# Placement of the key/value projection matmuls among the local-attention value matmuls on TensorE

A Trainium2 kernel in raw Bass, reviewed for correctness before it was run.

## The reference

~~~python
import numpy as np
import jax
import jax.numpy as jnp
def _softmax(x, axis=-1):
    return jax.nn.softmax(x, axis=axis)
def _gelu(x):
    return jax.nn.gelu(x, approximate=True)
def _silu(x):
    return jax.nn.silu(x)
def _sigmoid(x):
    return jax.nn.sigmoid(x)
def _layernorm(x, axis=-1, eps=1e-05):
    m = jnp.mean(x, axis=axis, keepdims=True)
    v = jnp.var(x, axis=axis, keepdims=True)
    return (x - m) / jnp.sqrt(v + eps)
def _scatter_add(tgt, idx, src, axis=0):
    return tgt.at[idx].add(src)
def _segment_sum(src, seg, n):
    return jax.ops.segment_sum(src, seg, n)
kernel_name = 'mk_decoder_preln_d1_seqx_r8_44514e'
def setup_inputs(seed: int=0):
    np.random.seed(seed)
    _w = jnp.asarray
    def _rec_inputs():
        import jax
        import jax.numpy as jnp
        _rk = jax.random.key(seed)
        x = -0.0005207 + 1.001 * jax.random.normal(jax.random.fold_in(_rk, 1), (4, 256, 128), jnp.float32)
        _lenS = 256 - jax.random.randint(jax.random.fold_in(_rk, 7), (4,), 0, max(1, 256 // 4) + 1, jnp.int32)
        _lenS2 = 512 - jax.random.randint(jax.random.fold_in(_rk, 8), (4,), 0, max(1, 512 // 4) + 1, jnp.int32)
        _ctx_1024P = jax.random.normal(jax.random.fold_in(_rk, 11), (4, 16, 128), jnp.float32)
        _ctx_1024c = jax.random.dirichlet(jax.random.fold_in(_rk, 511), 0.3 * jnp.ones((16,), jnp.float32), (4, 512))
        _ctx_1024t = jnp.einsum('bsk,bkd->bsd', _ctx_1024c, _ctx_1024P)
        _ctx_1024t = _ctx_1024t * jax.lax.rsqrt(jnp.mean(jnp.square(_ctx_1024t)) + 1e-12) * 0.953939
        ctx_1024 = -1.52775e-05 + 0.999936 * (_ctx_1024t + 0.3 * jax.random.normal(jax.random.fold_in(_rk, 611), (4, 512, 128), jnp.float32))
        return (x, ctx_1024)
    x, ctx_1024 = _rec_inputs()
    def _L0_attn_setup():
        import math
        import jax, jax.numpy as jnp
        import numpy as np
        HID = 128
        H = 8
        D = HID // H
        CHUNK = 12
        PAST = 13 - 1
        FUT = 0
        CTX = CHUNK + PAST + FUT
        SOFTCAP = 50.0
        Q_SCALE = D ** (-0.5) / math.log(2)
        K_SCALE = math.log(1.0 + math.e) / math.log(2)
        def _extract_block_context(x, num_blocks):
            xp = jnp.pad(x, ((0, 0), (PAST, FUT + CHUNK - 1), (0, 0), (0, 0)))
            idx = jnp.arange(num_blocks)[:, None] * CHUNK + jnp.arange(CTX)[None, :]
            return xp[:, idx]
        def _rel_shift(x):
            B, Hh, nb, bs, pos_len = x.shape
            x = jnp.pad(x, ((0, 0), (0, 0), (0, 0), (0, 0), (0, CTX + 1 - pos_len)))
            x = x.reshape(B, Hh, nb, bs * (CTX + 1))[..., :bs * CTX]
            return x.reshape(B, Hh, nb, bs, CTX)
        key = jax.random.key(seed)
        ks = jax.random.split(key, 8)
        B, S = (4, 768)
        P = CTX + 1
        std = HID ** (-0.5)
        return {'hidden_states': jax.random.normal(ks[0], (B, S, HID), jnp.float32), 'position_embeddings': jax.random.normal(ks[1], (P, HID), jnp.float32), 'Wq': jax.random.normal(ks[2], (HID, HID), jnp.float32) * std, 'Wk': jax.random.normal(ks[3], (HID, HID), jnp.float32) * std, 'Wv': jax.random.normal(ks[4], (HID, HID), jnp.float32) * std, 'Wpost': jax.random.normal(ks[5], (HID, HID), jnp.float32) * std, 'Wrel': jax.random.normal(ks[6], (HID, HID), jnp.float32) * std, 'per_dim_scale': jnp.zeros((D,), jnp.float32)}
    _L0_attn_all = _L0_attn_setup()
    _L0_attn_in = {k: v for k, v in _L0_attn_all.items() if k in ('position_embeddings', 'Wq', 'Wk', 'Wv', 'Wpost', 'Wrel', 'per_dim_scale')}
    del _L0_attn_all
    def _L0_xattn_setup():
        import jax, jax.numpy as jnp
        import numpy as np
        DIM = 128
        HEADS = 16
        DHEAD = 64
        INNER = HEADS * DHEAD
        EPS = 1e-05
        def layer_norm(x, g, b):
            mu = jnp.mean(x, axis=-1, keepdims=True)
            var = jnp.mean(jnp.square(x - mu), axis=-1, keepdims=True)
            return (x - mu) * jax.lax.rsqrt(var + EPS) * g + b
        def apply_rope(x, cos, sin):
            d2 = x.shape[-1] // 2
            x1, x2 = (x[..., :d2], x[..., d2:])
            return jnp.concatenate([x1 * cos - x2 * sin, x2 * cos + x1 * sin], axis=-1)
        key = jax.random.key(seed)
        ks = jax.random.split(key, 10)
        B, N, S = (8, 32, 512)
        latents = jax.random.normal(ks[0], (B, N, DIM), dtype=jnp.float32)
        context = jax.random.normal(ks[1], (B, S, DIM), dtype=jnp.float32)
        cos = jax.random.uniform(ks[2], (S, DHEAD // 2), dtype=jnp.float32)
        sin = jax.random.uniform(ks[3], (S, DHEAD // 2), dtype=jnp.float32)
        init = lambda k, shp, fan_in: jax.random.normal(k, shp, dtype=jnp.float32) / np.sqrt(fan_in)
        return {'latents': latents, 'context': context, 'cos': cos, 'sin': sin, 'ln_lat_g': jnp.ones((DIM,), jnp.float32), 'ln_lat_b': jnp.zeros((DIM,), jnp.float32), 'ln_ctx_g': jnp.ones((DIM,), jnp.float32), 'ln_ctx_b': jnp.zeros((DIM,), jnp.float32), 'Wq': init(ks[4], (DIM, INNER), DIM), 'Wkv': init(ks[5], (DIM, 2 * INNER), DIM), 'Wo': init(ks[6], (INNER, DIM), INNER), 'bo': jnp.zeros((DIM,), jnp.float32)}
    _L0_xattn_all = _L0_xattn_setup()
    _L0_xattn_in = {k: v for k, v in _L0_xattn_all.items() if k in ('cos', 'sin', 'ln_lat_g', 'ln_lat_b', 'ln_ctx_g', 'ln_ctx_b', 'Wq', 'Wkv', 'Wo', 'bo')}
    del _L0_xattn_all
    def _L0_ffn_setup():
        import jax, jax.numpy as jnp
        import numpy as np
        K = 3
        TAU = 1.0
        EPS = 1e-08
        def _route_dense(z, k, tau):
            topi = jax.lax.top_k(z, k)[1]
            topv = jnp.take_along_axis(z, topi, axis=1)
            w = jax.nn.softmax(topv / (tau + EPS), axis=1)
            N, L = z.shape
            dw = jnp.zeros((N, L), z.dtype)
            dw = dw.at[jnp.arange(N)[:, None], topi].add(w)
            return dw
        def _apply_mixture(x, dw, W):
            y = jnp.zeros((x.shape[0], W.shape[1]), x.dtype)
            for e in range(W.shape[0]):
                y = y + x @ W[e].T * dw[:, e:e + 1]
            return y
        key = jax.random.key(seed)
        ks = jax.random.split(key, 8)
        B, T, D_in, H, D_out, L, d_addr = (4, 256, 128, 512, 128, 12, 64)
        def unitize(U):
            U = U - U.mean(axis=1, keepdims=True)
            return U / (jnp.linalg.norm(U, axis=1, keepdims=True) + EPS)
        x = jax.random.normal(ks[0], (B, T, D_in), jnp.float32)
        P_w = jax.random.normal(ks[1], (d_addr, D_in), jnp.float32) / np.sqrt(D_in)
        U1 = unitize(jax.random.normal(ks[2], (L, d_addr), jnp.float32))
        U2 = unitize(jax.random.normal(ks[3], (L, d_addr), jnp.float32))
        U3 = unitize(jax.random.normal(ks[4], (L, d_addr), jnp.float32))
        W1 = jax.random.normal(ks[5], (L, H, D_in), jnp.float32)
        W1 = W1 / jnp.linalg.norm(W1.reshape(L, -1), axis=1)[:, None, None]
        W2 = jax.random.normal(ks[6], (L, D_out, H), jnp.float32)
        W2 = W2 / jnp.linalg.norm(W2.reshape(L, -1), axis=1)[:, None, None]
        b2 = jax.random.normal(ks[7], (L, D_out), jnp.float32)
        b2 = b2 / jnp.linalg.norm(b2, axis=1, keepdims=True)
        return {'x': x, 'P_w': P_w, 'U1': U1, 'U2': U2, 'U3': U3, 'W1': W1, 'W2': W2, 'b2': b2}
    _L0_ffn_all = _L0_ffn_setup()
    _L0_ffn_in = {k: v for k, v in _L0_ffn_all.items() if k in ('P_w', 'U1', 'U2', 'U3', 'W1', 'W2', 'b2')}
    del _L0_ffn_all
    return {'x': x, 'ctx_1024': ctx_1024, 'L0_attn_position_embeddings': _L0_attn_in['position_embeddings'], 'L0_attn_Wq': _L0_attn_in['Wq'], 'L0_attn_Wk': _L0_attn_in['Wk'], 'L0_attn_Wv': _L0_attn_in['Wv'], 'L0_attn_Wpost': _L0_attn_in['Wpost'], 'L0_attn_Wrel': _L0_attn_in['Wrel'], 'L0_attn_per_dim_scale': _L0_attn_in['per_dim_scale'], 'L0_xattn_cos': _L0_xattn_in['cos'], 'L0_xattn_sin': _L0_xattn_in['sin'], 'L0_xattn_ln_lat_g': _L0_xattn_in['ln_lat_g'], 'L0_xattn_ln_lat_b': _L0_xattn_in['ln_lat_b'], 'L0_xattn_ln_ctx_g': _L0_xattn_in['ln_ctx_g'], 'L0_xattn_ln_ctx_b': _L0_xattn_in['ln_ctx_b'], 'L0_xattn_Wq': _L0_xattn_in['Wq'], 'L0_xattn_Wkv': _L0_xattn_in['Wkv'], 'L0_xattn_Wo': _L0_xattn_in['Wo'], 'L0_xattn_bo': _L0_xattn_in['bo'], 'L0_ffn_P_w': _L0_ffn_in['P_w'], 'L0_ffn_U1': _L0_ffn_in['U1'], 'L0_ffn_U2': _L0_ffn_in['U2'], 'L0_ffn_U3': _L0_ffn_in['U3'], 'L0_ffn_W1': _L0_ffn_in['W1'], 'L0_ffn_W2': _L0_ffn_in['W2'], 'L0_ffn_b2': _L0_ffn_in['b2']}
def reference(x, ctx_1024, L0_attn_position_embeddings, L0_attn_Wq, L0_attn_Wk, L0_attn_Wv, L0_attn_Wpost, L0_attn_Wrel, L0_attn_per_dim_scale, L0_xattn_cos, L0_xattn_sin, L0_xattn_ln_lat_g, L0_xattn_ln_lat_b, L0_xattn_ln_ctx_g, L0_xattn_ln_ctx_b, L0_xattn_Wq, L0_xattn_Wkv, L0_xattn_Wo, L0_xattn_bo, L0_ffn_P_w, L0_ffn_U1, L0_ffn_U2, L0_ffn_U3, L0_ffn_W1, L0_ffn_W2, L0_ffn_b2):
    import jax
    import jax.numpy as jnp
    def _L0_attn_ref(hidden_states, position_embeddings, Wq, Wk, Wv, Wpost, Wrel, per_dim_scale):
        import math
        import jax, jax.numpy as jnp
        import numpy as np
        HID = 128
        H = 8
        D = HID // H
        CHUNK = 12
        PAST = 13 - 1
        FUT = 0
        CTX = CHUNK + PAST + FUT
        SOFTCAP = 50.0
        Q_SCALE = D ** (-0.5) / math.log(2)
        K_SCALE = math.log(1.0 + math.e) / math.log(2)
        def _extract_block_context(x, num_blocks):
            xp = jnp.pad(x, ((0, 0), (PAST, FUT + CHUNK - 1), (0, 0), (0, 0)))
            idx = jnp.arange(num_blocks)[:, None] * CHUNK + jnp.arange(CTX)[None, :]
            return xp[:, idx]
        def _rel_shift(x):
            B, Hh, nb, bs, pos_len = x.shape
            x = jnp.pad(x, ((0, 0), (0, 0), (0, 0), (0, 0), (0, CTX + 1 - pos_len)))
            x = x.reshape(B, Hh, nb, bs * (CTX + 1))[..., :bs * CTX]
            return x.reshape(B, Hh, nb, bs, CTX)
        B, S, _ = hidden_states.shape
        nb = (S + CHUNK - 1) // CHUNK
        pad = nb * CHUNK - S
        q = (hidden_states @ Wq.T).reshape(B, S, H, D)
        k = (hidden_states @ Wk.T).reshape(B, S, H, D)
        v = (hidden_states @ Wv.T).reshape(B, S, H, D)
        q = q * (Q_SCALE * jax.nn.softplus(per_dim_scale))
        k = k * K_SCALE
        q_blocked = jnp.pad(q, ((0, 0), (0, pad), (0, 0), (0, 0))).reshape(B, nb, CHUNK, H, D)
        k_ctx = _extract_block_context(k, nb)
        v_ctx = _extract_block_context(v, nb)
        matrix_ac = jnp.einsum('bnchd,bnkhd->bhnck', q_blocked, k_ctx)
        rel_k = (position_embeddings @ Wrel.T).reshape(-1, H, D)
        matrix_bd = jnp.einsum('bnchd,phd->bhncp', q_blocked, rel_k)
        matrix_bd = _rel_shift(matrix_bd)
        logits = matrix_ac + matrix_bd
        logits = jnp.tanh(logits / SOFTCAP) * SOFTCAP
        attn = jax.nn.softmax(logits, axis=-1)
        out = jnp.einsum('bhnck,bnkhd->bnchd', attn, v_ctx)
        out = out.reshape(B, nb * CHUNK, H * D)[:, :S]
        return out @ Wpost.T
    def _L0_xattn_ref(latents, context, cos, sin, ln_lat_g, ln_lat_b, ln_ctx_g, ln_ctx_b, Wq, Wkv, Wo, bo):
        import jax, jax.numpy as jnp
        import numpy as np
        DIM = 128
        HEADS = 16
        DHEAD = 64
        INNER = HEADS * DHEAD
        EPS = 1e-05
        def layer_norm(x, g, b):
            mu = jnp.mean(x, axis=-1, keepdims=True)
            var = jnp.mean(jnp.square(x - mu), axis=-1, keepdims=True)
            return (x - mu) * jax.lax.rsqrt(var + EPS) * g + b
        def apply_rope(x, cos, sin):
            d2 = x.shape[-1] // 2
            x1, x2 = (x[..., :d2], x[..., d2:])
            return jnp.concatenate([x1 * cos - x2 * sin, x2 * cos + x1 * sin], axis=-1)
        b, n, _ = latents.shape
        s = context.shape[1]
        lat = layer_norm(latents, ln_lat_g, ln_lat_b)
        ctx = layer_norm(context, ln_ctx_g, ln_ctx_b)
        q = (lat @ Wq).reshape(b, n, HEADS, DHEAD).transpose(0, 2, 1, 3)
        kv = ctx @ Wkv
        k, v = jnp.split(kv, 2, axis=-1)
        k = k.reshape(b, s, HEADS, DHEAD).transpose(0, 2, 1, 3)
        v = v.reshape(b, s, HEADS, DHEAD).transpose(0, 2, 1, 3)
        k = apply_rope(k, cos[None, None], sin[None, None])
        scale = DHEAD ** (-0.5)
        attn = jnp.einsum('bhnd,bhsd->bhns', q, k) * scale
        attn = jnp.clip(attn, -11.0, 11.0)
        attn = jax.nn.softmax(attn, axis=-1)
        out = jnp.einsum('bhns,bhsd->bhnd', attn, v)
        out = out.transpose(0, 2, 1, 3).reshape(b, n, INNER)
        return out @ Wo + bo
    def _L0_ffn_ref(x, P_w, U1, U2, U3, W1, W2, b2):
        import jax, jax.numpy as jnp
        import numpy as np
        K = 3
        TAU = 1.0
        EPS = 1e-08
        def _route_dense(z, k, tau):
            topi = jax.lax.top_k(z, k)[1]
            topv = jnp.take_along_axis(z, topi, axis=1)
            w = jax.nn.softmax(topv / (tau + EPS), axis=1)
            N, L = z.shape
            dw = jnp.zeros((N, L), z.dtype)
            dw = dw.at[jnp.arange(N)[:, None], topi].add(w)
            return dw
        def _apply_mixture(x, dw, W):
            y = jnp.zeros((x.shape[0], W.shape[1]), x.dtype)
            for e in range(W.shape[0]):
                y = y + x @ W[e].T * dw[:, e:e + 1]
            return y
        B, T, D = x.shape
        x_flat = x.reshape(B * T, D)
        x_addr = x_flat @ P_w.T
        dw1 = _route_dense(x_addr @ U1.T, K, TAU)
        dw2 = _route_dense(x_addr @ U2.T, K, TAU)
        dw3 = _route_dense(x_addr @ U3.T, K, TAU)
        h = _apply_mixture(x_flat, dw1, W1)
        h = jax.nn.gelu(h, approximate=False)
        y = _apply_mixture(h, dw2, W2)
        y = y + dw3 @ b2
        return y.reshape(B, T, -1)
    x = x + _L0_attn_ref(_layernorm(x, axis=-1), L0_attn_position_embeddings, L0_attn_Wq, L0_attn_Wk, L0_attn_Wv, L0_attn_Wpost, L0_attn_Wrel, L0_attn_per_dim_scale)
    x = x + _L0_xattn_ref(_layernorm(x, axis=-1), ctx_1024, L0_xattn_cos, L0_xattn_sin, L0_xattn_ln_lat_g, L0_xattn_ln_lat_b, L0_xattn_ln_ctx_g, L0_xattn_ln_ctx_b, L0_xattn_Wq, L0_xattn_Wkv, L0_xattn_Wo, L0_xattn_bo)
    x = x + _L0_ffn_ref(_layernorm(x, axis=-1), L0_ffn_P_w, L0_ffn_U1, L0_ffn_U2, L0_ffn_U3, L0_ffn_W1, L0_ffn_W2, L0_ffn_b2)
    return x
_drawn_inputs = setup_inputs
def setup_inputs(seed=0):
    import zlib
    import numpy as np
    out = dict(_drawn_inputs(seed))
    spreads = {'L0_attn_per_dim_scale': (0.0, 0.1),
     'L0_xattn_ln_lat_g': (1.0, 0.6),
     'L0_xattn_ln_lat_b': (0.0, 0.694),
     'L0_xattn_ln_ctx_g': (1.0, 0.2),
     'L0_xattn_ln_ctx_b': (0.0, 0.1),
     'L0_xattn_bo': (0.0, 0.1)}
    factors = {'L0_xattn_cos': 4.535,
     'L0_xattn_sin': 4.505,
     'L0_ffn_U1': 8.0,
     'L0_ffn_U2': 8.0,
     'L0_ffn_W1': 8.0,
     'L0_ffn_W2': 8.0}
    for name, (base, spread) in spreads.items():
        noise = np.random.default_rng([zlib.crc32(name.encode()), seed]).standard_normal(out[name].shape)
        drawn = base * np.exp(spread * noise) if base else spread * noise
        out[name] = jnp.asarray(drawn.astype(out[name].dtype))
    for name, factor in factors.items():
        out[name] = (out[name] * factor).astype(out[name].dtype)
    return out
~~~

## The kernel before

This version passed the check below.

Parts that the change does not touch are left out, as marked.

~~~python
from contextlib import ExitStack
import numpy as np
import concourse.bass as bass
from concourse import mybir
P = 128
BANK = 512
F32 = mybir.dt.float32
F32R = mybir.dt.float32r
ALU = mybir.AluOpType
ACT = mybir.ActivationFunctionType
AX_X = mybir.AxisListType.X
def decoder_layer(nc, x, ctx_in, pos, a_wq, a_wk, a_wv, a_wpost, a_wrel, a_pds,
                  rope_cos, rope_sin, lat_g, lat_b, ctx_g, ctx_b, x_wq, x_wkv, x_wo, x_bo,
                  f_pw, f_u1, f_u2, f_u3, f_w1, f_w2, f_b2, out):
    B, S, D = x.shape
    NT = B * S // P
    TPB = S // P
    HALF_TOK = B * S // 2
    EPS = 1e-5
    HA, CH, PAST = 8, 12, 12
    DA = D // HA
    CTX = CH + PAST
    NPOS = pos.shape[0]
    NB = -(-S // CH)
    SPAD = PAST + NB * CH
    G = 4
    GK = G * CTX
    Q_SCALE = DA ** -0.5 / float(np.log(2))
    K_SCALE = float(np.log(1 + np.e) / np.log(2))
    CAP = 50.0
    VG = 4
    NV = B * NB // VG
    VRING = B * NB // 2
    SC = ctx_in.shape[1]
    KC = SC // P
    NCT = B * KC
    HX, DX = 16, 64
    HG = 8
    NG = B * HX // HG
    STEPS = B * HX
    GC = HG * DX
    QH = 4
    NQ = B * HX // QH
    NPAIR = B * HX // 2
    PPB = HX // 2
    GP = HG // 2
    KH = KC // 2
    ERING = 4
    X_SCALE = DX ** -0.5
    E_LO, E_HI = float(np.exp(-11.0)), float(np.exp(11.0))
    UNITS = 2 * KC
    K_LEAD, V_LEAD = 2 * KC - 1, KC
    CHK = HX * DX // P
    NE, HID = f_w1.shape[0], f_w1.shape[1]
    HC = HID // P
    DADDR = f_pw.shape[0]
    NR, TOPK = 3, 3
    FILL = 8 - TOPK
    LOWEST, TAKEN = -3.0e38, 3.0e38
    RING = 4
    REST = 32
    SPLIT = REST + NE
    EG = BANK // D
    NEG = NE // EG
    assert B == 4 and S == 256 and D == P and SC == BANK and GC == BANK and VRING % VG == 0 and NPOS == CTX + 1
    with ExitStack() as ctx:
        def sb(name, shape, dt=F32, where=ctx):
            return where.enter_context(nc.sbuf_tensor(name, shape, dt))
        def sem(name):
            return ctx.enter_context(nc.semaphore(name))
        bd_dram = nc.dram_tensor("bd_dram", [CH, NPOS * G, B * 2 * NB], F32, kind="Internal").ap()
        psum = ctx.enter_context(nc.psum_tensor("psum", [P, 8, BANK], F32))
        def local_bank(b):
            return 7 - b
        EARLY = 8
# ... lines 76 to 88 left out
        NSTAT = LN_F + NT
# ... lines 90 to 115 left out
        kM = sb("kM", [P, B, SPAD, G], F32, first)
        bd = sb("bd", [GK, CH, B, 2, NB], F32, first)
        xT4 = sb("xT4", [P, B, SPAD, G], F32, first)
        aw = sb("aw", [P, 5, D], F32, first)
# ... lines 120 to 129 left out
        xT = sb("xT", [P, B, S], F32, projected)
        bd_raw = sb("bd_raw", [NPOS * G, CH, B, 2, NB], F32, projected)
        projected.close()
        logits = sb("logits", [GK, 2, 2, S], F32, first)
# ... lines 134 to 181 left out
        NAMES = """ld_x0 ld_x1 ld_aw ld_pos ld_pds pds_done ld_ctx0 ld_ctx1 ld_ctx2 ld_ctx3 ld_raw0 ld_raw1 ld_rope
# ... lines 183 to 195 left out
        W_ORDER = (0, 2, 1, 3, 4, 5)
        UNIT = [(kind, KC * g + n) for g in range(2) for kind in "kv" for n in range(KC)]
        UNIT_BANK = [3 - m % 2 for m in range(UNITS)] + [2] * UNITS
        ROUND_VALUES, ROUND_KEYS = {}, {}
# ... lines 200 to 212 left out
        LATENT_ROUNDS = (1, 2, 3)
        CONTEXT_ROUND = {0: 1, PPB - 2: 2, 2 * PPB - 2: 3}
# ... lines 215 to 218 left out
        MISC_BANK = 6
        MISC = [("keys", 0), ("queries", 0), ("keys", 1), ("keys", 2)]
# ... lines 221 to 229 left out
        MISC_NO = {what: n for n, what in enumerate(MISC)}
        def pv_bank(p):
            return 4 if p % 2 == 0 else 7
        FREED = STEPS - HG + 1
        ROUTE = {"weights": FREED, "tokens": FREED + 1, "address": FREED + 2, "scores": FREED + 3,
                 "chosen": FREED + 4, "softmax": FREED + 5, "turn": FREED + 6}
        NORM_ROUND = (B - 1) * PPB - 1
        ROUTE_2 = {"tokens": 3, "address": 4, "scores": 5, "chosen": 6, "softmax": 7, "turn": 8}
        HIDDEN = {NE: [(0, range(0, HC // 2))], NE + 1: [(0, range(HC // 2, HC))], 2 * NE - 1: [(1, range(HC))]}
        BIAS = {1: ("turn", 0), 2: ("product", 0), 9: ("turn", 1), 10: ("product", 1)}
# ... lines 240 to 289 left out
        def _(pool):
# ... lines 291 to 317 left out
            pool.wait_ge(s["consts"], 7)
            pool.memset(bd_raw[:, :, :, :, NB - 1], 0.0).then_inc(s["consts"], 1)
            pool.memset(ones[:, :], 1.0).then_inc(s["consts"], 1)
            rstd_of(LN_X, NT // 2)
# ... lines 322 to 396 left out
        def _(act):
# ... lines 398 to 433 left out
            weight_hi(0)
            full, tail = NB - 1, S - (NB - 1) * CH
            for b in range(B):
                act.wait_ge(s["bd_ps"], b + 1)
# ... lines 438 to 505 left out
                    act.wait_ge(s["score_ps"], 2 * (p - 2))
                act.activation(kT[:, p % 3, :], bank(MISC_BANK), ACT.Copy).then_inc(s["misc_read"], 1)
            def queries_out(j):
                misc_wait(("queries", j))
                if j >= 2:
                    act.wait_ge(s["score_ps"], QH * (j - 1))
                act.activation(q_t[:, j % 2, :, :], bank(MISC_BANK).rearrange("p (a t) -> p a t", t=S), ACT.Copy).then_inc(s["misc_read"], 1)
            def exponent(i):
                act.wait_ge(s["score_ps"], i + 1)
                if i >= ERING:
                    act.wait_ge(s["pv_ps"], i - ERING + 1)
                    act.wait_ge(s["part_done"], i - ERING + 1)
                a = 2 * (i % 2)
                act.activation(e_sb[:, i % ERING, :, :, :].rearrange("p a k t -> p (a k t)"),
                               psum[:, a:a + 2, :].rearrange("p a b -> p (a b)"), ACT.Exp, scale=X_SCALE).then_inc(s["exp_done"], 1)
            def weights_hi(n):
                act.wait_ge(s["wt_ps"], n + 1)
                ps = bank(6).rearrange("p (c q) -> p c q", q=P)
                dst = w1T_hi[:, n, :, :] if n < NE else w2T_hi[:, :, n - NE, :]
                act.activation(dst, ps, ACT.Copy).then_inc(s["wt_hi_done"], 1)
            def tokens_hi(n):
                act.wait_ge(s["xe_done"], n + 1)
                if n >= 3:
                    act.wait_ge(s["h_ps"], n - 2)
                act.activation(xeT_hi[:, n % 3, :], xeT[:, n % 2, :], ACT.Copy).then_inc(s["xeT_hi_done"], 1)
            def route(half, stage, at):
                if stage == "tokens":
                    act.wait_ge(s["fT_ps"], half + 1)
                    act.activation(xnT[:, half, :], bank(at), ACT.Copy).then_inc(s["fT_done"], 1)
                elif stage == "address":
                    act.wait_ge(s["addr_ps"], half + 1)
                    act.activation(addrT[:, :], bank(at, DADDR), ACT.Copy).then_inc(s["addr_done"], 1)
                elif stage == "chosen":
                    act.wait_ge(s["zsh_done"], half + 1)
                    act.activation(ez[:, :, :], zsh[:, :, :], ACT.Exp).then_inc(s["ez_done"], 1)
                elif stage == "turn":
                    act.wait_ge(s["dw1_ps"], half + 1)
                    if half == 0:
                        act.wait_ge(s["fill_done"], 3)
                    act.activation(dw1T[0:NE, half, :], bank(at, NE), ACT.Copy).then_inc(s["dw1_hi_done"], 1)
            def route_2(n):
                for stage in ROUTE_2:
                    if ROUTE_2[stage] == n:
                        route(1, stage, 7)
            keys_turned(0)
            queries_out(0)
            keys_turned(1)
            keys_turned(2)
            exponent(0)
            exponent(1)
            def route_1(i):
                if i == ROUTE["weights"]:
                    act.wait_ge(s["rt_ps"], 1)
                    act.activation(pwT[:, :], psum[:, 5, 0:DADDR], ACT.Copy).then_inc(s["rt_done"], 1)
                    act.activation(uT[:, :], psum[0:DADDR, 5, P:P + NR * NE], ACT.Copy).then_inc(s["rt_done"], 1)
                for stage in ROUTE:
                    if ROUTE[stage] == i:
                        route(0, stage, 5)
            for r in range(NPAIR):
                if r + 1 < NPAIR:
                    exponent(2 * r + 2)
                    exponent(2 * r + 3)
                if r in CONTEXT_ROUND:
                    misc_wait(("context", CONTEXT_ROUND[r]))
                    context_f(CONTEXT_ROUND[r])
                if r in ROUND_VALUES:
                    value_unit(ROUND_VALUES[r])
                if r % 2 == 0 and r // 2 + 1 < NQ:
                    queries_out(r // 2 + 1)
                route_1(2 * r)
                if r in extras and extras[r][0] == "latents":
                    misc_wait(extras[r])
                    latents_f(extras[r][1])
                if r + 3 < NPAIR:
                    keys_turned(r + 3)
                route_1(2 * r + 1)
            weights_hi(0)
            tokens_hi(0)
            tokens_hi(1)
            for n in range(2 * NE):
                if n < 2 * NE - 2:
                    tokens_hi(n + 2)
                if n < 2 * NE - 1:
                    weights_hi(n + 1)
                if n in BIAS and BIAS[n][0] == "turn":
                    half = BIAS[n][1]
                    act.wait_ge(s["dw3_ps"], half + 1)
                    act.activation(dw3T[:, :], bank(7, NE), ACT.Copy).then_inc(s["dw3_done"], 1)
                route_2(n)
                if n % NE == NE - 1:
                    half = n // NE
                    for c in range(HC):
                        act.wait_ge(s["h_ps"], n + 1)
                        if half:
                            act.wait_ge(s["h_lo_done"], c + 1)
                        act.activation(h_f[:, c, :], bank(c), ACT.Gelu).then_inc(s["h_f_done"], 1)
                for half, chunks in HIDDEN.get(n, []):
                    for c in chunks:
                        act.wait_ge(s["h_f_done"], half * HC + c + 1)
                        act.activation(h_hi[:, half, c, :], h_f[:, c, :], ACT.Copy).then_inc(s["h_hi_done"], 1)
        @block.tensor
        def _(pe):
            pe.wait_ge(s["chain_pool"], 2)
            pe.wait_ge(s["ld_aw"], 80)
            for i in range(4):
                mm = pe.transpose(psum[:, 0, i * P:(i + 1) * P], aw[:, i, :], ident[:, :])
            mm.then_inc(s["awT_ps"], 1)
            pe.wait_ge(s["ld_pos"], 16)
            pe.transpose(psum[:, 1, 0:P], aw[:, 4, :], ident[:, :])
            pe.transpose(psum[:, 1, P:P + NPOS], pos_sb[:, :], ident[0:NPOS, 0:NPOS]).then_inc(s["awT_ps"], 1)
            for i in range(NT):
                pe.wait_ge(s["xn_done"], i + 1)
                mm = pe.transpose(psum[:, 2 + i // 4, (i % 4) * P:(i % 4 + 1) * P], xn[:, i, :], ident[:, :])
                if i % 4 == 3:
                    mm.then_inc(s["xT_ps"], 1)
            pe.wait_ge(s["awT_done"], 3)
            pe.matmul(psum[:, 1, 256:256 + NPOS], awT[:, 4, :], posT[:, :], start=True, stop=True).then_inc(s["rel_ps"], 1)
            for w, at, ps in ((0, 7, "q_ps"), (1, 5, "k_ps")):
                for j in range(2):
                    pe.wait_ge(s["xT_done"], j + 1)
                    pe.matmul(bank(at - j), awT[:, w, :], xT[:, 2 * j:2 * j + 2, :], start=True, stop=True).then_inc(s[ps], 1)
            def window(n):
                u, i = divmod(n, VG)
                if i == 0 and u >= EARLY:
                    pe.wait_ge(s["vbd_done"], u - 1)
                elif i == 0 and u >= 3:
                    pe.wait_ge(s["vbd_done"], u - 2)
                b, m = divmod(n, NB)
                pe.wait_ge(s["xT4_done"], b + 1)
                mm = pe.matmul(psum[0:GK, window_bank(u), i * D:(i + 1) * D],
                               xT4[:, b, CH * m:CH * m + CTX, :].rearrange("p t g -> p (t g)"), awT[:, 2, :], start=True, stop=True)
                if i == VG - 1:
                    mm.then_inc(s["vwin_ps"], 1)
            def turn_context(b, at, done):
                pe.wait_ge(s["ctxn_done"], KC * (b + 1))
                for t in range(KC):
                    mm = pe.transpose(psum[:, at, t * P:(t + 1) * P], ctx_sb[:, KC * b + t, :], ident[:, :])
                mm.then_inc(s[done], 1)
            def unit(m, parts=range(3)):
                kind, n = UNIT[m]
                g, t = divmod(n, KC)
                b, hg = divmod(g, HX // HG)
                wc = (0 if kind == "k" else HX * DX) + hg * GC
                if 0 in parts:
                    before = bank_before(m)
                    if before >= 0:
                        pe.wait_ge(s["rope_done" if UNIT[before][0] == "k" else "v_done"], UNIT[before][1] + 1)
                    elif m == 1:
                        pe.wait_ge(s["vbd_done"], 6)
                    pe.wait_ge(s["ctx_lo_done"], b + 1)
                    if g < 2:
                        pe.wait_ge(s["w_lo_done"], W_ORDER.index(wc // GC) + 1)
                o = bank(UNIT_BANK[m])
                hi, lo = (c[:, b % 2, t * P:(t + 1) * P] for c in (ctx_hi, ctx_lo))
                for part in parts:
                    c, w_ = ((hi, wkv_hi), (hi, wkv_lo), (lo, wkv_hi))[part]
                    mm = pe.matmul(o, c, w_[:, wc:wc + GC], start=(part == 0), stop=(part == 2))
                if 2 in parts:
                    mm.then_inc(s["unit_ps"], 1)
            def relative(b):
                pe.wait_ge(s["qM_done"], 2 * (b // 2 + 1))
                if b >= 2:
                    pe.wait_ge(s["kM_done"], G * (b - 1))
                else:
                    pe.wait_ge(s["qM_done"], 2 * (b + 1))
                pe.matmul(psum[0:NPOS * G, local_bank(b), :], relM[:, :, :].rearrange("p n g -> p (n g)"),
                          qM[:, b, :, :], start=True, stop=True).then_inc(s["bd_ps"], 1)
            def local_logits(b):
                pe.wait_ge(s["bd_raw_done"], 2 * (b + 1))
                out3 = bank(local_bank(b), GK).rearrange("p (h t) -> p h t", h=2)
                for n in range(NB):
                    e = min(CH * (n + 1), S)
                    mm = pe.matmul(out3[:, :, CH * n:e], kM[:, b, CH * n:CH * n + CTX, :].rearrange("p t g -> p (t g)"),
                                   qM[:, b, :, CH * n:e], start=True, stop=True)
                    for k in range(6):
                        if n == (2 * k + 1) * NB // 12:
                            unit(2 * b + k // 3, [k % 3])
                mm.then_inc(s["logit_ps"], 1)
            def local_values(b, between):
                pe.wait_ge(s["prob_done"], b + 1)
                if b:
                    pe.wait_ge(s["rec_done"], b)
                else:
                    pe.wait_ge(s["v_done"], KC)
                for half in range(2):
                    r = slice(64 * half, 64 * half + 64)
                    mm = pe.matmul(psum[r, 3, 0:S], mask_v[:, :, :].rearrange("p g d -> p (g d)"), pr[:, b, half, :],
                                   start=True, stop=True)
                mm.then_inc(s["sum_ps"], 1)
                between = list(between)
                for n in range(NB):
                    bn = NB * b + n
                    e = min(CH * (n + 1), S)
                    pe.wait_ge(s["vbd_done"], bn // VG + 1)
                    for half in range(2):
                        r = slice(64 * half, 64 * half + 64)
                        mm = pe.matmul(psum[r, local_bank(b), CH * n:e], vbd[:, bn % VRING, r], pr[:, b, half, CH * n:e], start=True, stop=True)
                    if n == NB - 1:
                        mm.then_inc(s["oa_ps"], 1)
                    for k in range(6):
                        if n == (6 * (k // 3) + 3) * NB // 12:
                            unit(UNITS + 2 * b + k // 3, [k % 3])
                    for what, arg in between[n * len(between) // NB:(n + 1) * len(between) // NB]:
                        if what == "window":
                            window(arg)
                        elif what == "project":
                            local_project(arg)
                        elif what == "latents":
                            pe.wait_ge(s["vbd_done"], NV - 2)
                            turn_latents(0, 1, "lat_ps")
                        elif what == "keys":
                            if arg == 0:
                                pe.wait_ge(s["x1_done"], 2 * TPB)
                            turn_keys(arg)
                        else:
                            queries(arg)
            def local_project(b):
                pe.wait_ge(s["oT_done"], b + 1)
                for i in range(TPB):
                    t = TPB * b + i
                    mm = pe.matmul(psum[:, local_bank(b), i * D:(i + 1) * D], oT[:, t * P:(t + 1) * P], awT[:, 3, :], start=True, stop=True)
                mm.then_inc(s["ya_ps"], 1)
            def turn_latents(pair, at, done):
                for i in range(4):
                    t = 4 * pair + i
                    pe.wait_ge(s["lat_in_done"], t + 1)
                    mm = pe.transpose(psum[:, at, i * P:(i + 1) * P], xn[:, t, :], ident[:, :])
                mm.then_inc(s[done], 1)
            def misc_free(what):
                if MISC_NO[what]:
                    pe.wait_ge(s["misc_read"], MISC_NO[what])
            def turn_keys(p):
                g, h = divmod(p, GP)
                pe.wait_ge(s["k_rot_done"], KC * (g + 1))
                misc_free(("keys", p))
                for t in range(KC):
                    mm = pe.transpose(psum[:, MISC_BANK, t * P:(t + 1) * P], k_rot[g % 2][:, t, h * P:(h + 1) * P], ident[:, :])
                mm.then_inc(s["misc_ps"], 1)
            def queries(j):
                b, four = divmod(j, HX // QH)
                pe.wait_ge(s["lat_lo_done"], b // 2 + 1)
                if b == 0:
                    pe.wait_ge(s["w_lo_done"], 5 + QH * four // HG)
                misc_free(("queries", j))
                toks = slice(b * S, (b + 1) * S)
                for a in range(QH // 2):
                    cols = slice((QH * four + 2 * a) * DX, (QH * four + 2 * a + 2) * DX)
                    o = psum[:, MISC_BANK, a * S:(a + 1) * S]
                    pe.matmul(o, wq_hi[:, cols], lat_hi[:, toks], start=True, stop=False)
                    pe.matmul(o, wq_hi[:, cols], lat_lo[:, toks], start=False, stop=False)
                    mm = pe.matmul(o, wq_lo[:, cols], lat_hi[:, toks], start=False, stop=True)
                mm.then_inc(s["misc_ps"], 1)
            pe.wait_ge(s["xT_done"], 2)
            for n in range(VG):
                window(n)
            pe.wait_ge(s["relM_done"], G)
            for b in range(B):
                relative(b)
                if b in (1, 2):
                    for n in range(b * VG, (b + 1) * VG):
                        window(n)
            turn_context(0, 3, "ct_ps")
            for n in range(3 * VG, 6 * VG):
                window(n)
            pe.wait_ge(s["kM_done"], 2 * G)
            pe.wait_ge(s["ctx_f_done"], 1)
            for b in range(B):
                local_logits(b)
            for n in range(6 * VG, 8 * VG):
                window(n)
            pe.wait_ge(s["mask_done"], 2)
            LATE = B * NB - 2 * VG
            windows = [range(8 * VG, VRING), range(VRING, VRING + 5 * VG), range(VRING + 5 * VG, LATE)]
            for b in range(B - 1):
                between = [("window", n) for n in windows[b]]
                if b:
                    between.insert(len(between) // 2, ("project", b - 1))
                local_values(b, between)
            local_values(B - 1, [("window", n) for n in range(LATE, B * NB)] + [("keys", 0), ("project", B - 2), ("latents", 0), ("queries", 0), ("keys", 1), ("keys", 2)])
            def scores(i):
                p, half = divmod(i, 2)
                j = p // 2
                if half == 0:
                    pe.wait_ge(s["misc_read"], max(MISC_NO["keys", p], MISC_NO["queries", j]) + 1)
                if i >= 2:
                    pe.wait_ge(s["exp_done"], i - 1)
                for t in range(KH):
                    kt = KH * half + t
                    for a in range(2):
                        rows = slice(DX * a, DX * a + DX)
                        mm = pe.matmul(psum[:, 2 * (i % 2) + a, t * S:(t + 1) * S], kT[rows, p % 3, kt * P:(kt + 1) * P],
                                       q_t[rows, j % 2, p % 2, :], start=True, stop=True)
                mm.then_inc(s["score_ps"], 1)
            def weigh_values(i):
                p, half = divmod(i, 2)
                g, pp = divmod(p, GP)
                pe.wait_ge(s["clip_done"], i + 1)
                pe.wait_ge(s["v_done"], KC * (g + 1))
                if half == 0 and p >= 2:
                    pe.wait_ge(s["ox_done"], p - 1)
                for t in range(KH):
                    kt = KH * half + t
                    for a in range(2):
                        mm = pe.matmul(psum[DX * a:DX * a + DX, pv_bank(p), 0:S], v_sb[g % 2][:, kt, 2 * pp + a, :],
                                       e_sb[:, i % ERING, a, t, :], start=(kt == 0), stop=(kt == KC - 1))
                mm.then_inc(s["pv_ps"], 1)
            def sum_weights(p):
                pe.wait_ge(s["es_done"], p + 1)
                if p == 0:
                    pe.wait_ge(s["consts"], 9)
                for a in range(2):
                    mm = pe.matmul(psum[DX * a:DX * a + DX, pv_bank(p), S:2 * S], ones[:, :], e_part[:, p % 2, 0, a, :],
                                   start=True, stop=True)
                mm.then_inc(s["den_ps"], 1)
            def project(b, t, o):
                pe.wait_ge(s["ld_wo"], 16)
                pe.wait_ge(s["ox_done"], PPB * (b + 1))
                for c in range(CHK):
                    mm = pe.matmul(o, o_t[:, b % 2, c, t * P:(t + 1) * P], wo_sb[:, c, :], start=(c == 0), stop=(c == CHK - 1))
                return mm
            pe.wait_ge(s["vbd_done"], NV)
            pe.wait_ge(s["lat_f_done"], 1)
            local_project(B - 1)
            pe.wait_ge(s["x1_done"], NT - TPB)
            pe.wait_ge(s["v_done"], UNITS)
            scores(0)
            pe.wait_ge(s["rec_done"], B)
            pe.wait_ge(s["x1_done"], NT)
            scores(1)
            def turn_weights(n):
                pe.wait_ge(s[f"ld_w{n % RING}"], 16 * (n // RING + 1))
                if n:
                    pe.wait_ge(s["wt_lo_done"], n)
                for c in range(HC):
                    mm = pe.transpose(psum[:, 6, c * P:(c + 1) * P], w_raw[:, n % RING, c, :], ident[:, :])
                mm.then_inc(s["wt_ps"], 1)
            def spread_weights(n):
                half, e = divmod(n, NE)
                pe.wait_ge(s["dw1_lo_done"], half + 1)
                if n == 0:
                    pe.wait_ge(s["spread_done"], 1)
                elif n == 1:
                    pe.wait_ge(s["ox_done"], NPAIR - 1)
                else:
                    pe.wait_ge(s["xe_done"], n - 1)
                pe.matmul(bank(5 - n % 2), spread[:, e, :], dw1T[:, half, :], start=True, stop=True).then_inc(s["spread_ps"], 1)
            def route(half, stage, at):
                if stage == "tokens":
                    if half:
                        pe.wait_ge(s["bias_done"], 4)
                    for i in range(4):
                        t = 4 * half + i
                        pe.wait_ge(s["fn_done"], t + 1)
                        mm = pe.transpose(psum[:, at, i * P:(i + 1) * P], xn[:, t, :], ident[:, :])
                    mm.then_inc(s["fT_ps"], 1)
                elif stage == "address":
                    pe.wait_ge(s["fT_done"], half + 1)
                    pe.matmul(bank(at, DADDR), pwT[:, :], xnT[:, half, :], start=True, stop=True).then_inc(s["addr_ps"], 1)
                elif stage == "scores":
                    pe.wait_ge(s["addr_done"], half + 1)
                    for i in range(4):
                        mm = pe.matmul(psum[:, at, i * NR * NE:(i + 1) * NR * NE], addrT[:, i * P:(i + 1) * P], uT[:, :], start=True, stop=True)
                    mm.then_inc(s["z_ps"], 1)
                elif stage == "turn":
                    pe.wait_ge(s["dw_done"], half + 1)
                    for i in range(4):
                        mm = pe.transpose(psum[0:NE, at, i * P:(i + 1) * P], dw[:, half, i, 0, :], ident[:, :])
                    mm.then_inc(s["dw1_ps"], 1)
            def route_1(i):
                if i == ROUTE["weights"]:
                    pe.wait_ge(s["v_done"], NG * KC)
                    pe.wait_ge(s["ld_pw"], 16)
                    pe.wait_ge(s["ld_u"], 48)
                    pe.transpose(psum[:, 5, 0:DADDR], pw_sb[:, :], ident[0:DADDR, 0:DADDR])
                    pe.transpose(psum[0:DADDR, 5, P:P + NR * NE], u_sb[:, :], ident[0:NR * NE, 0:NR * NE]).then_inc(s["rt_ps"], 1)
                if i == ROUTE["tokens"]:
                    pe.wait_ge(s["rt_done"], 2)
                for stage in ROUTE:
                    if ROUTE[stage] == i:
                        route(0, stage, 5)
            for r in range(NPAIR):
                if r + 1 < NPAIR:
                    scores(2 * r + 2)
                    scores(2 * r + 3)
                if r in CONTEXT_ROUND:
                    misc_free(("context", CONTEXT_ROUND[r]))
                    turn_context(CONTEXT_ROUND[r], MISC_BANK, "misc_ps")
                if r in ROUND_VALUES:
                    unit(ROUND_VALUES[r])
                if r % 2 == 0 and r // 2 + 1 < NQ:
                    queries(r // 2 + 1)
                route_1(2 * r)
                weigh_values(2 * r)
                weigh_values(2 * r + 1)
                sum_weights(r)
                if r in extras:
                    what = extras[r]
                    misc_free(what)
                    if what[0] == "latents":
                        turn_latents(what[1], MISC_BANK, "misc_ps")
                    else:
# ... lines 907 to 983 left out
        def _(dve):
# ... lines 985 to 1037 left out
            def values_masked(u):
                dve.wait_ge(s["vwin_ps"], u + 1)
                if VG * u >= VRING:
                    dve.wait_ge(s["oa_ps"], (VG * (u + 1) - 1 - VRING) // NB + 1)
                at = VG * u % VRING
                dve.tensor_tensor(vbd[:, at:at + VG, :].rearrange("p n (h e) -> p (n h) e", h=2),
# ... lines 1044 to 1079 left out
            def add_positions(b):
# ... lines 1081 to 1083 left out
                if b >= 2:
                    dve.wait_ge(s["prob_done"], b - 1)
                full, tail = NB - 1, S - (NB - 1) * CH
                ps = psum[0:GK, local_bank(b), :].rearrange("p (h t) -> p h t", h=2)
                dst = logits[:, b % 2, :, :]
# ... lines 1089 to 1341 left out
_INS = ["x", "ctx_1024", "L0_attn_position_embeddings", "L0_attn_Wq", "L0_attn_Wk", "L0_attn_Wv",
# ... lines 1343 to 1346 left out
_OUTS = [((4, 256, 128), "float32")]
def kernel(**inputs):
# ... lines 1349 to 1354 left out
    for name in _INS:
        a = _np.ascontiguousarray(inputs[name])
        arrays[f"in_{name}_dram"] = a
        args.append(nc.dram_tensor(f"in_{name}_dram", a.shape, _mybir.dt.from_np(a.dtype), kind="ExternalInput").ap())
    for i, (shape, dtype) in enumerate(_OUTS):
        dt = _mybir.dt.from_np(_np.dtype(dtype))
        args.append(nc.dram_tensor(f"out_{i}_dram", shape, dt, kind="ExternalOutput").ap())
# ... lines 1362 to 1365 left out
~~~

## The change

Each K or V projection unit of the cross-attention is three accumulating matmuls (hi·hi, hi·lo, lo·hi); those of units 0 to 15 fill gaps in the local-attention loops. The change gives `local_values` the spacing `local_logits` already uses, so the six matmuls of two units fall evenly over the 22 blocks of a batch. They no longer arrive as two bursts of three. The goal is a smoother TensorE stream with the same arithmetic, banks and semaphores.

~~~diff
--- before.py
+++ after.py
@@ -702,9 +702,9 @@
                         mm = pe.matmul(psum[r, local_bank(b), CH * n:e], vbd[:, bn % VRING, r], pr[:, b, half, CH * n:e], start=True, stop=True)
                     if n == NB - 1:
                         mm.then_inc(s["oa_ps"], 1)
                     for k in range(6):
-                        if n == (6 * (k // 3) + 3) * NB // 12:
+                        if n == (2 * k + 1) * NB // 12:
                             unit(UNITS + 2 * b + k // 3, [k % 3])
                     for what, arg in between[n * len(between) // NB:(n + 1) * len(between) // NB]:
                         if what == "window":
                             window(arg)
~~~

## The check

The check is the build for the chip, then a run in the instruction-level simulator with its race detector on. The run must end, and the outputs must be finite and agree with the reference within bounds. The ways it can end:

A. it passes
B. a data race: two accesses to the same memory (SBUF, PSUM or DRAM) that nothing orders, a PSUM bank conflict among them
C. a semaphore race: a wait that different increments can meet, or an increment or clear that is not ordered with a wait and can change what the wait sees
D. deadlock or hang: instructions wait on each other for ever, whether the build finds the cycle, the simulator stops, or the run times out
E. NaN or inf turns up in an output or on the way
F. wrong values: finite, but they differ from the reference by more than the check allows
G. a read of memory that was never written or still holds another tile's data, or an access out of bounds
H. the build refuses the kernel: no space, an operand or instruction that the hardware rules do not allow, or a check of the builder such as low-precision accumulation
I. the chip stops the program with an error

## The review, before the run

**Numbers.** NB = 22. The old rule put all three parts at n = 5 and all three at n = 16. The new rule gives n = 1, 5, 9 for the first unit of a batch and n = 12, 16, 20 for the second. `unit_ps` rises only on part 2, so each unit completes four blocks later. Part 0, which carries the waits, comes four blocks earlier.

**PSUM accumulation.** Units 8..15 use bank 2 (`UNIT_BANK ... + [2] * UNITS`). The group now stays open across other matmuls, and a `start=True` in bank 2 would clear its written-bits. Sums go to bank 3, values and `local_project` to banks 7..4, latents to bank 1, and keys and queries to bank 6. `window_bank` is not shown. Windows from u = 8 wait on `vbd_done` and `xT4_done` and never on a unit's evacuation, so the passing version already implies that they avoid bank 2. Safe.

**Reuse of bank 2.** Part 0 waits for `rope_done` or `v_done` of the unit before it, and parts 1 and 2 follow in PE order. There is no new race, and the increment counts are unchanged. Operands and shapes are the same, and the three products add in the same order.

**Order against in-order consumers.** This is the real risk: moving a producer in PE order can close a cycle.
- First units, part 0 at n = 1 instead of 5: only b = 1 completes a window in that span (u = 11 at n = 4). It matters only if VectorE masks window 11 before it ropes unit 9, which is unlikely.
- Second units, part 0 at n = 12 instead of 16: in b = 0 window 9 completes at n = 14, and in b = 1 window 13 completes at n = 13. A cycle needs VectorE to handle these before it ropes the preceding unit. That code is hidden. Completion order makes it safe, with less slack.

**Batch 3, the least trusted place.** `between` has 8 windows plus keys 0, project, latents, queries 0, keys 1 and keys 2, which is 14 items. Slices `n * 14 // 22` put keys 0 at n = 14, project at 15, latents at 17, queries 0 at 18, keys 1 at 20 and keys 2 at 21.
- Unit 15 (a value unit) used to complete at n = 16, before latents and queries. It now has part 1 at n = 16 and part 2 at n = 20, after `queries(0)`.
- `queries(0)` calls `misc_free(("queries", 0))`. `MISC_NO` is 1 there, so PE waits for `misc_read >= 1`, which comes from ScalarE's `keys_turned(0)`. It also waits for `lat_lo_done >= 1`, which depends on the latents being evacuated.
- ScalarE's visible sequence is `keys_turned(0)`, `queries_out(0)`, `keys_turned(1)`, `keys_turned(2)`, `exponent(0)`, with nothing between. `exponent(0)` needs `scores(0)`, and PE issues that only after `v_done >= UNITS` = 8, which includes unit 15.
- If ScalarE evacuates value units here, as its `value_unit` does in the later rounds, its copy of unit 15 must therefore stand before `keys_turned(0)`. That copy needs unit 15's `unit_ps` increment, the sixteenth.

The cycle is then: PE at n = 18 waits for `keys_turned(0)`, ScalarE waits for unit 15, and unit 15's last matmul is at n = 20 behind PE's wait. The engine streams are in order, so nothing breaks it. The old placement completed unit 15 at n = 16 and avoided the cycle.

**What could save it.** VectorE might evacuate units 12..15, with `lat_lo` on another engine or earlier in VectorE's order. The hidden lines leave that open. ScalarE owning `value_unit` makes it the less likely reading.

**Uninitialised reads and space.** No tensor, index or allocation changes.

Chances: A 15%, B 2%, C 1%, D 79%, E 0.5%, F 1.5%, G 0.5%, H 0.3%, I 0.2%.

Forecast: D.

## The result

The version deadlocked.

~~~text
DeadlockException: Deadlock detected!
simulate(): machine quiescent with 15 timeline(s) still parked — deadlock:
  core 0 I-2125: parked on SemWait { wait: SyncWait { sync_type: semaphore, id: 172, ant_name: Some("lat_lo_done"), wait_mode: sem_ge_imm, wait_value: Some(1), wait_reg: None }, receive_overhead_ns: 12 }
  core 0 I-244: parked on SemWait { wait: SyncWait { sync_type: semaphore, id: 179, ant_name: Some("clip_done"), wait_mode: sem_ge_imm, wait_value: Some(1), wait_reg: None }, receive_overhead_ns: 35 }
  core 0 I-246: parked on DeviceAcquire { device: Engine { engine: Pool, component: WAIT_STAGE }, role: OTHER, parts: DeviceParts { mask: 65535, mode: 0 } }
  core 0 I-248: parked on DeviceAcquire { device: Engine { engine: Pool, component: WAIT_STAGE }, role: OTHER, parts: DeviceParts { mask: 65535, mode: 0 } }
  core 0 I-250: parked on DeviceAcquire { device: Engine { engine: Pool, component: WAIT_STAGE }, role: OTHER, parts: DeviceParts { mask: 65535, mode: 0 } }
  core 0 I-252: parked on DeviceAcquire { device: Engine { engine: Pool, component: WAIT_STAGE }, role: OTHER, parts: DeviceParts { mask: 65535, mode: 0 } }
  core 0 I-254: parked on DeviceAcquire { device: Engine { engine: Pool, component: WAIT_STAGE }, role: OTHER, parts: DeviceParts { mask: 65535, mode: 0 } }
  core 0 I-256: parked on DeviceAcquire { device: Engine { engine: Pool, component: WAIT_STAGE }, role: OTHER, parts: DeviceParts { mask: 65535, mode: 0 } }
  core 0 I-258: parked on DeviceAcquire { device: Engine { engine: Pool, component: WAIT_STAGE }, role: OTHER, parts: DeviceParts { mask: 65535, mode: 0 } }
  core 0 I-260: parked on DeviceAcquire { device: Engine { engine: Pool, component: WAIT_STAGE }, role: OTHER, parts: DeviceParts { mask: 65535, mode: 0 } }
  core 0 I-4910: parked on SemWait { wait: SyncWait { sync_type: semaphore, id: 171, ant_name: Some("lat_hi_done"), wait_mode: sem_ge_imm, wait_value: Some(1), wait_reg: None }, receive_overhead_ns: 7 }
  core 0 I-4912: parked on DeviceAcquire { device: Engine { engine: DVE, component: WAIT_STAGE }, role: OTHER, parts: DeviceParts { mask: 65535, mode: 0 } }
  core 0 I-726: parked on SemWait { wait: SyncWait { sync_type: semaphore, id: 164, ant_name: Some("unit_ps"), wait_mode: sem_ge_imm, wait_value: Some(16), wait_reg: None }, receive_overhead_ns: 8 }
  core 0 I-728: parked on DeviceAcquire { device: Engine { engine: Activation, component: WAIT_STAGE }, role: OTHER, parts: DeviceParts { mask: 65535, mode: 0 } }
[cut]
~~~

## The repair

A later version passed the same check. Against the failing version:

~~~diff
--- before.py
+++ after.py
@@ -697,19 +697,19 @@
                     bn = NB * b + n
                     e = min(CH * (n + 1), S)
                     pe.wait_ge(s["vbd_done"], bn // VG + 1)
                     for half in range(2):
                         r = slice(64 * half, 64 * half + 64)
                         mm = pe.matmul(psum[r, local_bank(b), CH * n:e], vbd[:, bn % VRING, r], pr[:, b, half, CH * n:e], start=True, stop=True)
                     if n == NB - 1:
                         mm.then_inc(s["oa_ps"], 1)
                     for k in range(6):
-                        if n == (2 * k + 1) * NB // 12:
+                        if n == ((2 * k + 1) * NB // 12 if b + 1 < B else 2 * k + 1):
                             unit(UNITS + 2 * b + k // 3, [k % 3])
                     for what, arg in between[n * len(between) // NB:(n + 1) * len(between) // NB]:
                         if what == "window":
                             window(arg)
                         elif what == "project":
                             local_project(arg)
                         elif what == "latents":
                             pe.wait_ge(s["vbd_done"], NV - 2)
                             turn_latents(0, 1, "lat_ps")
~~~

## Why

The fault is the new placement rule in `local_values`, `if n == (2 * k + 1) * NB // 12:`, in the last batch only.

**Counting the trips.** NB is 22. The old rule issued all three parts of a batch's first unit at n = 5 and all three parts of its second at n = 16. The new rule gives n = 1, 5, 9 and n = 12, 16, 20. `local_logits` has already issued units 0 to 7, so `unit(UNITS + 2 * b + k // 3, ...)` with b = 3 and k = 3 to 5 is unit 15. Its last part raises `unit_ps` to 16. That part moved from n = 16 to n = 20.

In batch 3 the `between` list holds 8 windows and 6 further items. `n * len(between) // NB` puts keys 0 at n = 14, project at 15, latents at 17, queries 0 at 18, keys 1 at 20 and keys 2 at 21.

**Code order on TensorE.** `queries(0)` at n = 18 now stands before unit 15's last part at n = 20. Under the old rule that part stood before `queries(0)`.

**The cycle.**
- TensorE is at n = 18. The first wait in `queries` is `pe.wait_ge(s["lat_lo_done"], b // 2 + 1)`, which is 1 for b = 0. The tool shows I-2125 parked on `lat_lo_done` with `wait_value: Some(1)`. Among the lines shown, only `queries` waits on that semaphore.
- I-4910 is parked on `lat_hi_done` at 1, with I-4912 queued behind it for the DVE wait stage. VectorE therefore still lacks the high half; that it makes the low half from it is inferred, since those lines are left out.
- I-726 is parked on `unit_ps` at 16, with I-728 queued behind it for the Activation wait stage. ScalarE is waiting for unit 15.
- Unit 15's last matmul stands at n = 20, behind TensorE's own wait at n = 18.

The link from ScalarE to `lat_hi_done` is inferred, because its producer is left out. VectorE itself waits on that semaphore. GpSimd is parked on `clip_done`, which needs the exponentials, hence the scores and `queries(0)`. ScalarE is the engine that fits. The GpSimd entries are a consequence and not a cause.

A second loop lies behind the first. After `lat_lo_done`, `queries(0)` calls `misc_free`, which waits for `misc_read` at 1. ScalarE gives that in `keys_turned(0)`. `scores(0)`, and so `exponent(0)`, comes after the parked `queries(0)` on TensorE, so ScalarE's stop at unit 15 lies before `exponent(0)`. The shown calls from `keys_turned(0)` to `exponent(0)` name no value unit, so the stop very likely lies before `keys_turned(0)`. Satisfying only `lat_lo_done` would then leave this loop closed; not run.

**The repair.** The one changed line is `if n == ((2 * k + 1) * NB // 12 if b + 1 < B else 2 * k + 1):`. For b = 3 the parts fall at n = 1, 3, 5 and 7, 9, 11. Unit 15 completes at n = 11, before keys 0, latents and queries 0. ScalarE's wait for 16 can then be met without anything behind `queries(0)`.

This cures the cycle by restoring producer before waiter in TensorE's order. No wait or increment is removed. Batches 0 to 2 keep the even spacing. TensorE got past them in the failing run, and the later version passed with them unchanged.

The evidence does not settle the hidden ScalarE order between unit 15 and the latents, beyond the parked wait. One of the 15 parked entries is also cut off.

## On a chip

A chip would hang too: the wait and the matmul that would release it are in one TensorE stream, and the Trainium skill's TensorE page says matmuls stay in program order, with only weight loads pulled ahead. The page "Debugging Trainium Hangs" lists an unsatisfiable set of semaphore waits among the usual causes of a hang. No chip run is shown.

## The review in hindsight

The review forecast D and found the right place. The step that decided it was laying out batch 3's slices and seeing "part 2 at n = 20, after `queries(0)`", then asking which engine needs the sixteenth `unit_ps` increment before it can release `queries(0)`. The run shows exactly that wait, `unit_ps` at 16, on ScalarE.

One detail is off. The review closed its cycle with "PE at n = 18 waits for `keys_turned(0)`", that is, through `misc_read`. In `queries` the `lat_lo_done` wait is written before `misc_free`, so TensorE stops there first, and the reported loop runs through `lat_hi_done` and `lat_lo_done`. The review mentioned `lat_lo_done` but followed it only as far as the evacuation of the latents.

Its escape clause did not apply: it needed VectorE to evacuate units 12..15, and the tool shows ScalarE waiting for the sixteenth unit. The clause also named only `lat_lo`. The low half appears to depend on a high half, which would have to be free of unit 15 as well; the lines that show who makes either are left out. The claim that batches 0 and 1 stay safe held.

## What to carry to other kernels

When work is respread inside an in-order engine stream, list for each trip what else is issued there, and check that no producer has moved past a wait that depends, through other engines, on its result. An even spacing that is safe in most batches can fail in the one whose gaps hold different items, so count the slots of the last batch separately. Unchanged totals of increments and waits do not show that a schedule is free of cycles. Follow every wait of the blocked step upstream, in the order in which the code writes them.
